# A change to a kernel

A Trainium2 kernel in Tile. Each change is traced through the code before it is run; then its result is given, and at the end why.

## The inputs

From the reference program:

~~~python
kernel_name = 'mk_xattn_ffn_d2_seqx_r4_0a30f8'
~~~

The reference program's inputs, by name, type and shape:

~~~text
x: float32 [16, 112, 256]
ctx_1024: float32 [16, 375, 256]
mask_BxS_bk1: bool [16, 112]
L0_xattn_Wq: float32 [256, 1024]
L0_xattn_Wk: float32 [256, 1024]
L0_xattn_Wv: float32 [256, 1024]
L0_xattn_Wo: float32 [1024, 256]
L0_xattn_bo: float32 [256]
L0_ffn_gate_w: float32 [2, 256]
L0_ffn_w1: float32 [2, 256, 1024]
L0_ffn_b1: float32 [2, 1024]
L0_ffn_w2: float32 [2, 1024, 256]
L0_ffn_b2: float32 [2, 256]
L0_ffn_sw1: float32 [256, 1024]
L0_ffn_sb1: float32 [1024]
L0_ffn_sw2: float32 [1024, 256]
L0_ffn_sb2: float32 [256]
L1_ffn_weight_int8: int8 [256, 256]
L1_ffn_weight_scale: float32 [256, 1]
L1_ffn_bias: float32 [256]
~~~

## The kernel

This version passes the check below.

~~~python
from collections import deque
from contextlib import ExitStack
import concourse.bass as bass
import concourse.tile as tile
from concourse import bass_isa, mybir
from concourse._compat import with_exitstack
from concourse.masks import make_identity
F32 = mybir.dt.float32
I32 = mybir.dt.int32
BF16 = mybir.dt.bfloat16
I8 = mybir.dt.int8
U8 = mybir.dt.uint8
AF = mybir.ActivationFunctionType
ALU = mybir.AluOpType
AX = mybir.AxisListType
PSUM = bass.MemoryType.PSUM
P = 128
B, S, D = 16, 112, 256
SK = 375
KC, NKC = 125, 3
H, DH = 16, 64
INNER = H * DH
HID = 1024
DC = D // P
MC = INNER // P
FC = HID // P
GB = 2
NG = B // GB
GT = GB * S
EPS_LN = 1e-5
EPS_Q = 1e-5
NEG_BIG = 1e9
QSCALE = DH ** -0.5
ESCALE = D ** -0.5
ROUND = 1.5 * 2.0**23
UN = 4
UD = INNER // UN
WARM = 4
RSQRT_SEED = 0x5F3759DF
@with_exitstack
def tile_kernel(
    ctx: ExitStack,
    tc: tile.TileContext,
    x,
    ctx_in,
    mask_t,
    wq,
    wk,
    wv,
    wo,
    bo,
    gate_wt,
    w1,
    b1_t,
    w2,
    b2_t,
    sw1,
    sb1_t,
    sw2,
    sb2_t,
    wi8_t,
    wscale,
    bias,
    out,
):
    nc = tc.nc
    ctx.enter_context(tc.manual_schedule())
    wpool = ctx.enter_context(tc.tile_pool(name="weights", bufs=1))
    const = ctx.enter_context(tc.tile_pool(name="const", bufs=1))
    ctxp = ctx.enter_context(tc.tile_pool(name="ctx", bufs=5))
    tmp = ctx.enter_context(tc.tile_pool(name="tmp", bufs=2))
    small = ctx.enter_context(tc.tile_pool(name="small", bufs=4))
    first_att = ExitStack()
    awpool = first_att.enter_context(tc.tile_pool(name="att_weights", bufs=1))
    act = first_att.enter_context(tc.tile_pool(name="act", bufs=2))
    ps_sc = ctx.enter_context(tc.tile_pool(name="ps_sc", bufs=2, space=PSUM))
    ps_pp = ctx.enter_context(tc.tile_pool(name="ps_pp", bufs=1, space=PSUM))
    ps_gen = ctx.enter_context(tc.tile_pool(name="ps_gen", bufs=3, space=PSUM))
    def gen(name):
        return ps_gen.tile([P, 512], F32, tag="gen", name=name)
    def turned(name):
        return ps_pp.tile([P, 512], F32, tag="pp", name=name)
    xall = const.tile([S, B, D], F32, tag="x", name="x")
    xs = [xall[:, b, :] for b in range(B)]
    ctx_nat = {}
    def load_ctx(b, again=False):
        t = ctxp.tile([KC, NKC, D], F32, tag="ctx_nat", name=f"ctx{b}_{int(again)}", bufs=3)
        nc.sync.dma_start(out=t, in_=ctx_in[b].rearrange("(c p) d -> p c d", p=KC))
        ctx_nat[b] = t
    def weight(src, name, dma, parts=1, pool=wpool):
        rows, cols = src.shape
        t = pool.tile([P, rows // P, cols], F32, tag=name, name=name)
        view = src.rearrange("(c p) n -> p c n", p=P)
        step = cols // parts
        for i in range(parts):
            sl = slice(i * step, (i + 1) * step)
            dma.dma_start(out=t[:, :, sl], in_=view[:, :, sl])
        return t
    t = ctxp.tile([KC, NKC, D], F32, tag="ctx_nat", name="ctx0_0", bufs=3)
    view = ctx_in[0].rearrange("(c p) d -> p c d", p=KC)
    nc.scalar.dma_start(out=t[:S], in_=view[:S])
    nc.sync.dma_start(out=xall[:, 0:2, :], in_=x[0:2].rearrange("b s d -> s b d"))
    nc.sync.dma_start(out=t[S:], in_=view[S:])
    ctx_nat[0] = t
    ones = const.tile([1, P], F32, tag="ones", name="ones")
    nc.vector.memset(ones, 1.0)
    nc.scalar.activation(ones[:, 0:1], ones[:, 1:2], AF.Identity)
    first_w = {
        n: awpool.tile([P, DC, INNER], F32, tag=n, name=n) for n in ("wk", "wq", "wv")
    }
    for k in range(UN):
        sl = slice(k * UD, (k + 1) * UD)
        for n, src, dma in (("wk", wk, nc.sync), ("wq", wq, nc.scalar), ("wv", wv, nc.sync)):
            dma.dma_start(
                out=first_w[n][:, :, sl], in_=src.rearrange("(c p) n -> p c n", p=P)[:, :, sl]
            )
        if k == 1:
            load_ctx(1)
    wk_sb, wq_sb, wv_sb = (first_w[n] for n in ("wk", "wq", "wv"))
    nc.sync.dma_start(out=xall[:, 2:4, :], in_=x[2:4].rearrange("b s d -> s b d"))
    wo_sb = weight(wo, "wo", nc.sync, 1, awpool)
    nc.sync.dma_start(out=xall[:, 4:, :], in_=x[4:].rearrange("b s d -> s b d"))
    sw1_sb = weight(sw1, "sw1", nc.sync)
    sw2_sb = weight(sw2, "sw2", nc.sync)
    w1_sb = [None, None]
    w2_sb = [None, None]
    for e in (1, 0):
        w1_sb[e] = weight(w1[e], f"w1_{e}", nc.sync)
        w2_sb[e] = weight(w2[e], f"w2_{e}", nc.sync)
    idle = tmp.tile([P, SK], F32, tag="e", name="idle", bufs=2)
    nc.vector.memset(idle, 0.0)
    pi = gen("pi")
    for _ in range(WARM):
        nc.tensor.matmul(pi[:, :SK], idle[:, :P], idle, start=True, stop=True)
    ident = const.tile([P, P], F32, tag="ident", name="ident")
    make_identity(nc, ident)
    def row_to_all(src, name):
        t = const.tile([S, D], F32, tag=name, name=name)
        nc.gpsimd.dma_start(out=t, in_=src.partition_broadcast(S))
        return t
    def small_const(src, name, dtype=F32):
        t = const.tile(list(src.shape), dtype, tag=name, name=name)
        nc.gpsimd.dma_start(out=t, in_=src)
        return t
    bo_bc = row_to_all(bo, "bo")
    gw_sb = small_const(gate_wt, "gate")
    b1_sb = small_const(b1_t, "b1")
    sb1_sb = small_const(sb1_t, "sb1")
    b2_sb = small_const(b2_t, "b2")
    sb2_sb = small_const(sb2_t, "sb2")
    mask_sb = small_const(mask_t, "mask", I32)
    ws_bc = row_to_all(wscale, "wscale")
    bias_bc = row_to_all(bias, "bias")
    wi8_sb = tmp.tile([P, DC, D // 4], I32, tag="m1", name="wi8")
    nc.gpsimd.dma_start(out=wi8_sb, in_=wi8_t.rearrange("(c p) n -> p c n", p=P))
    b2sum = const.tile([P, DC], F32, tag="b2sum", name="b2sum")
    negb = const.tile([S, B], F32, tag="negb", name="negb")
    wi_sb = const.tile([P, DC, D], BF16, tag="wi", name="wi")
    def late_constants():
        nc.vector.tensor_tensor(b2sum, b2_sb[:, 0, :], b2_sb[:, 1, :], ALU.add)
        nc.vector.tensor_tensor(b2sum, b2sum, sb2_sb, ALU.add)
        nc.vector.tensor_scalar(negb, mask_sb.bitcast(U8), 1.0, NEG_BIG, ALU.subtract, ALU.mult)
        nc.vector.tensor_copy(wi_sb, wi8_sb.bitcast(I8))
    waiting = deque()
    def pump(count):
        while waiting and count:
            waiting.popleft()()
            count -= 1
    def later(f):
        waiting.append(f)
    def finish(key):
        while key in open_chains:
            waiting.popleft()()
    open_chains = set()
    def chain(key, steps):
        open_chains.add(key)
        steps = list(steps)
        for f in steps[:-1]:
            later(f)
        def end():
            steps[-1]()
            open_chains.discard(key)
        later(end)
    def rsqrt(v, y, n, name):
        t = small.tile([S, n], F32, tag=f"rs_t{n}", name=f"t_{name}")
        w = small.tile([S, n], F32, tag=f"rs_w{n}", name=f"w_{name}")
        steps = [
            lambda: nc.vector.tensor_scalar(
                y.bitcast(I32), v.bitcast(I32), 1, None, ALU.logical_shift_right
            ),
            lambda: nc.vector.tensor_scalar(
                y.bitcast(I32), y.bitcast(I32), -1.0, float(RSQRT_SEED), ALU.mult, ALU.add
            ),
            lambda: nc.vector.tensor_scalar(w, v, -0.5, None, ALU.mult),
        ]
        for _ in range(3):
            if n == 1:
                steps.append(lambda: nc.vector.scalar_tensor_tensor(t, y, w, y, ALU.mult, ALU.mult))
            else:
                steps.append(lambda: nc.vector.tensor_tensor(t, y, y, ALU.mult))
                steps.append(lambda: nc.vector.tensor_tensor(t, t, w, ALU.mult))
            steps.append(
                lambda: nc.vector.scalar_tensor_tensor(y, t, 1.5, y, ALU.add, ALU.mult)
            )
        return steps
    normed = {}
    def norm(bs, name):
        n = len(bs)
        mv = small.tile([S, n, 2], F32, tag=f"mv{n}", name=f"mv_{name}_{bs[0]}")
        v = small.tile([S, n], F32, tag=f"var{n}", name=f"var_{name}_{bs[0]}")
        y = small.tile([S, n], F32, tag=f"rs_y{n}", name=f"y_{name}_{bs[0]}")
        steps = []
        for i, b in enumerate(bs):
            st = small.tile([S, 6], F32, tag="bn", name=f"bn_{name}_{b}")
            steps.append(lambda st=st, b=b: nc.vector.bn_stats(st, xs[b]))
            steps.append(lambda st=st, i=i: nc.vector.bn_aggr(mv[:, i, :], st))
        steps.append(
            lambda: nc.vector.tensor_scalar(v, mv[:, :, 1], EPS_LN, None, ALU.add)
        )
        steps += rsqrt(v, y, n, f"{name}_{bs[0]}")
        def rows(b, i):
            xn = tmp.tile([S, D], F32, tag="xn", name=f"xn_{name}_{b}", bufs=4)
            nc.vector.tensor_scalar(
                xn, xs[b], mv[:, i, 0:1], y[:, i : i + 1], ALU.subtract, ALU.mult
            )
            normed[name, b] = xn
        return steps + [lambda b=b, i=i: rows(b, i) for i, b in enumerate(bs)]
    def transposed(dst, src, name):
        pt = gen(f"pt_{name}")
        for c in range(DC):
            nc.tensor.transpose(
                pt[:, c * S : (c + 1) * S], src[:, c * P : (c + 1) * P], ident[:S, :S]
            )
        nc.scalar.copy(dst, pt[:, : DC * S].rearrange("p (c s) -> p c s", c=DC))
    ctxT, kT, vv, qT, xT0 = {}, {}, {}, {}, {}
    def ctxT_part(b, dc):
        if dc == 0:
            ctxT[b] = ctxp.tile([P, DC, SK], F32, tag="ctxT", name=f"ctxT{b}")
        pt = gen(f"pc_{b}_{dc}")
        for c in range(NKC):
            nc.tensor.transpose(
                pt[:, c * KC : (c + 1) * KC],
                ctx_nat[b][:, c, dc * P : (dc + 1) * P],
                ident[:KC, :KC],
            )
        if b == 0:
            nc.scalar.copy(ctxT[b][:, dc, :], pt[:, :SK])
        else:
            nc.vector.tensor_copy(ctxT[b][:, dc, :], pt[:, :SK])
    def make_kT(b, m, on_act):
        pk = gen(f"pk_{b}_{m}")
        for dc in range(DC):
            nc.tensor.matmul(
                pk[:, :SK],
                wk_sb[:, dc, m * P : (m + 1) * P],
                ctxT[b][:, dc, :],
                start=(dc == 0),
                stop=(dc == DC - 1),
            )
        t = act.tile([P, SK], F32, tag="kT", name=f"kT_{b}_{m}", bufs=2)
        if on_act:
            nc.scalar.copy(t, pk[:, :SK])
        else:
            nc.vector.tensor_copy(t, pk[:, :SK])
        kT[b, m] = t
    def make_v(b, k, cs):
        if cs[0] == 0:
            vv[b, k] = act.tile([KC, NKC, UD], F32, tag="v", name=f"v_{b}_{k}", bufs=1)
        pv = gen(f"pv_{b}_{k}_{cs[0]}")
        for n, c in enumerate(cs):
            for dc in range(DC):
                nc.tensor.matmul(
                    pv[:KC, n * UD : (n + 1) * UD],
                    ctxT[b][:, dc, c * KC : (c + 1) * KC],
                    wv_sb[:, dc, k * UD : (k + 1) * UD],
                    start=(dc == 0),
                    stop=(dc == DC - 1),
                )
        n = len(cs)
        nc.vector.tensor_copy(
            vv[b, k][:, cs[0] : cs[0] + n, :],
            pv[:KC, : n * UD].rearrange("p (c n) -> p c n", c=n),
        )
    def q_norm(g, at_once=False):
        bs = list(range(g * GB, (g + 1) * GB))
        steps = norm(bs, "l0")
        steps.append(
            lambda: [nc.gpsimd.tensor_tensor(xs[b], xs[b], bo_bc, ALU.add) for b in bs]
        )
        chain(("l0", g), steps)
        if at_once:
            finish(("l0", g))
    def q_turn(g, i):
        finish(("l0", g))
        if i == 0:
            xT0[g] = act.tile([P, DC, GT], F32, tag="xT0", name=f"xT0_{g}", bufs=1)
        transposed(
            xT0[g][:, :, i * S : (i + 1) * S], normed["l0", g * GB + i], f"x0_{g}_{i}"
        )
    def make_q(g, m):
        pq = gen(f"pq_{g}_{m}")
        for dc in range(DC):
            nc.tensor.matmul(
                pq[:, :GT],
                wq_sb[:, dc, m * P : (m + 1) * P],
                xT0[g][:, dc, :],
                start=(dc == 0),
                stop=(dc == DC - 1),
            )
        t = act.tile([P, GT], F32, tag="qT", name=f"qT_{g}_{m}", bufs=MC + 2)
        if m % 2:
            nc.vector.tensor_scalar(t, pq[:, :GT], QSCALE, None, ALU.mult)
        else:
            nc.scalar.mul(t, pq[:, :GT], QSCALE)
        qT[g, m] = t
    probs, pTs, oT = {}, {}, {}
    soft = {}
    def scores(u):
        b, k = divmod(u, UN)
        g, i = divmod(b, GB)
        for j2 in range(2):
            m = 2 * k + j2
            sc = ps_sc.tile([P, 2, 512], F32, tag="sc", name=f"sc_{b}_{m}")
            for j in range(2):
                r = slice(j * DH, (j + 1) * DH)
                nc.tensor.matmul(
                    sc[:S, j, :SK],
                    qT[g, m][r, i * S : (i + 1) * S],
                    kT[b, m][r, :],
                    start=True,
                    stop=True,
                )
            nmax = small.tile([S, 2], F32, tag="nmax", name=f"nmax_{b}_{m}")
            nc.vector.tensor_reduce(nmax, sc[:S, :, :SK], AX.X, ALU.max, negate=True)
            soft[u, j2] = (sc, nmax)
        probs[u] = []
    def exps(u, j2):
        sc, nmax = soft.pop((u, j2))
        den = small.tile([S, 2], F32, tag="den", name=f"den_{u}_{j2}")
        for j in range(2):
            p = act.tile([S, SK], F32, tag="p", name=f"p_{u}_{j2}_{j}", bufs=8)
            nc.scalar.activation(
                p, sc[:S, j, :SK], AF.Exp, bias=nmax[:, j : j + 1], accum_out=den[:, j : j + 1]
            )
            probs[u].append(p)
        soft[u, j2] = den
    def divide(u, j2):
        den = soft.pop((u, j2))
        rden = small.tile([S, 2], F32, tag="rden", name=f"rden_{u}_{j2}")
        nc.vector.reciprocal(rden, den)
        for j in range(2):
            p = probs[u][2 * j2 + j]
            nc.gpsimd.tensor_scalar(p, p, rden[:, j : j + 1], None, ALU.mult)
    def probs_T(p, name, on_act, pool, tag, bufs):
        pt = turned(f"pp_{name}")
        for c in range(NKC):
            nc.tensor.transpose(
                pt[:KC, c * S : (c + 1) * S], p[:, c * KC : (c + 1) * KC], ident[:S, :S]
            )
        t = pool.tile([KC, NKC * S], F32, tag=tag, name=f"pT_{name}", bufs=bufs)
        if on_act:
            nc.scalar.copy(t, pt[:KC, : NKC * S])
        else:
            nc.vector.tensor_copy(t, pt[:KC, : NKC * S])
        return t
    def unit_T(u, h):
        b, k = divmod(u, UN)
        pTs[u, h] = probs_T(probs[u][h], f"{b}_{k}_{h}", h >= 1, act, "pT", 4)
    def weighted(u):
        b, k = divmod(u, UN)
        if k == 0:
            oT[b] = act.tile([P, MC, S], F32, tag="oT", name=f"oT_{b}", bufs=1)
        pa = gen(f"pa_{b}_{k}")
        for j2 in range(2):
            for c in range(NKC):
                for j in range(2):
                    h = 2 * j2 + j
                    nc.tensor.matmul(
                        pa[j * DH : (j + 1) * DH, j2 * S : (j2 + 1) * S],
                        vv[b, k][:, c, h * DH : (h + 1) * DH],
                        pTs[u, h][:, c * S : (c + 1) * S],
                        start=(c == 0),
                        stop=(c == NKC - 1),
                    )
        nc.vector.tensor_copy(
            oT[b][:, 2 * k : 2 * k + 2, :],
            pa[:, : 2 * S].rearrange("p (c s) -> p c s", c=2),
        )
    ffn_in, masked = {}, {}
    def attention_out(b):
        po = gen(f"po_{b}")
        for m in range(MC):
            nc.tensor.matmul(
                po[:S, :D], oT[b][:, m, :], wo_sb[:, m, :], start=(m == 0), stop=(m == MC - 1)
            )
        nc.vector.tensor_tensor(xs[b], po[:S, :D], xs[b], ALU.add)
        chain(("l1", b), norm([b], "l1"))
    def ffn_turn(b):
        g, i = divmod(b, GB)
        if i == 0:
            ffn_in[g] = [
                tmp.tile([P, DC, GT], F32, tag=f"ffn_x{k}", name=f"ffn_x{k}_{g}") for k in range(2)
            ]
        finish(("l1", b))
        transposed(ffn_in[g][0][:, :, i * S : (i + 1) * S], normed["l1", b], f"x1_{b}")
    def gate(b):
        g, i = divmod(b, GB)
        xT, m1T = ffn_in[g]
        sl = slice(i * S, (i + 1) * S)
        pg = gen(f"pg_{b}")
        for dc in range(DC):
            nc.tensor.matmul(
                pg[:S, :2], xT[:, dc, sl], gw_sb[:, dc, :], start=(dc == 0), stop=(dc == DC - 1)
            )
        gs = small.tile([S, 2], F32, tag="gs", name=f"gs_{b}")
        nc.vector.tensor_copy(gs, pg[:S, :2])
        second = small.tile([S, 1], F32, tag="second", name=f"second_{b}")
        nc.vector.tensor_tensor(second, gs[:, 1:2], gs[:, 0:1], ALU.is_gt)
        m1 = tmp.tile([S, D], F32, tag="m1", name=f"m1_{b}")
        nc.gpsimd.tensor_scalar(m1, normed["l1", b], second, None, ALU.mult)
        masked[b] = m1
    def ffn_turn_masked(b):
        g, i = divmod(b, GB)
        transposed(ffn_in[g][1][:, :, i * S : (i + 1) * S], masked[b], f"m1_{b}")
    class Experts:
        def __init__(self, g):
            self.g, self.n, self.before = g, 0, None
            self.acc = None
            xT, m1T = ffn_in[g]
            self.steps = []
            for k, (src, wa, ba, wb) in enumerate(
                (
                    (xT, sw1_sb, sb1_sb, sw2_sb),
                    (m1T, w1_sb[1], b1_sb[:, 1, :], w2_sb[1]),
                    (xT, w1_sb[0], b1_sb[:, 0, :], w2_sb[0]),
                )
            ):
                self.steps += [(k, f, src, wa, ba, wb) for f in range(FC)]
        def second_layer(self, n, hT):
            _, f, _, _, _, wb = self.steps[n]
            for dc in range(DC):
                nc.tensor.matmul(
                    self.acc[:, dc, :GT],
                    wb[:, f, dc * P : (dc + 1) * P],
                    hT,
                    start=(n == 0),
                    stop=(n == len(self.steps) - 1),
                )
        def run(self, count):
            g = self.g
            if self.acc is None:
                self.acc = ps_sc.tile([P, 2, 512], F32, tag="sc", name=f"acc_{g}")
            for _ in range(count):
                n = self.n
                if n == len(self.steps):
                    return
                k, f, src, wa, ba, wb = self.steps[n]
                if k == 2 and f == 0:
                    xT, m1T = ffn_in[g]
                    nc.gpsimd.tensor_tensor(xT, xT, m1T, ALU.subtract)
                ph = gen(f"ph_{g}_{n}")
                for dc in range(DC):
                    nc.tensor.matmul(
                        ph[:, :GT],
                        wa[:, dc, f * P : (f + 1) * P],
                        src[:, dc, :],
                        start=(dc == 0),
                        stop=(dc == DC - 1),
                    )
                hT = tmp.tile([P, GT], F32, tag="hT", name=f"hT_{g}_{n}", bufs=3)
                if n % 2:
                    nc.vector.tensor_scalar(hT, ph[:, :GT], ba[:, f : f + 1], 0.0, ALU.add, ALU.max)
                else:
                    nc.scalar.activation(hT, ph[:, :GT], AF.Relu, bias=ba[:, f : f + 1])
                pump(1 + n % 2)
                if self.before is not None:
                    self.second_layer(n - 1, self.before)
                self.before = hT
                self.n += 1
        def end(self):
            g = self.g
            self.second_layer(len(self.steps) - 1, self.before)
            yT = []
            for dc in range(DC):
                t = tmp.tile([P, GT], F32, tag="yT", name=f"yT_{g}_{dc}")
                nc.scalar.activation(t, self.acc[:, dc, :GT], AF.Identity, bias=b2sum[:, dc : dc + 1])
                yT.append(t)
            self.yT = yT
        def add(self):
            g, yT = self.g, self.yT
            for i in range(GB):
                b = g * GB + i
                py = gen(f"py_{b}")
                for dc in range(DC):
                    nc.tensor.transpose(
                        py[:S, dc * P : (dc + 1) * P], yT[dc][:, i * S : (i + 1) * S], ident
                    )
                nc.vector.tensor_tensor(xs[b], py[:S, :D], xs[b], ALU.add)
            for i in range(GB):
                chain(("l2", g * GB + i), norm([g * GB + i], "l2"))
    xT2, es, rdens, aT = {}, {}, {}, {}
    def second_1(b):
        xT2[b] = tmp.tile([P, DC, S], F32, tag="xT2", name=f"xT2_{b}")
        finish(("l2", b))
        transposed(xT2[b], normed["l2", b], f"x2_{b}")
    def second_2(b):
        pe = gen(f"pe_{b}")
        for dc in range(DC):
            nc.tensor.matmul(
                pe[:S, :SK], xT2[b][:, dc, :], ctxT[b][:, dc, :], start=(dc == 0), stop=(dc == DC - 1)
            )
        e = tmp.tile([S, SK], F32, tag="e", name=f"e_{b}", bufs=2)
        nc.vector.tensor_scalar(e, pe[:S, :SK], ESCALE, negb[:, b : b + 1], ALU.mult, ALU.add)
        nmax = small.tile([S, 1], F32, tag="nmax2", name=f"nmax2_{b}")
        nc.vector.tensor_reduce(nmax, e, AX.X, ALU.max, negate=True)
        den = small.tile([S, 1], F32, tag="den2", name=f"den2_{b}")
        nc.scalar.activation(e, e, AF.Exp, bias=nmax, accum_out=den)
        rdens[b] = den
        es[b] = e
    def second_3(b):
        aT[b] = probs_T(es[b], f"l2_{b}", b % 2 == 0, tmp, "aT", 2)
    def second_4(b):
        pa = gen(f"pa2_{b}")
        for c in range(NKC):
            nc.tensor.matmul(
                pa[:S, :D],
                aT[b][:, c * S : (c + 1) * S],
                ctx_nat[b][:, c, :],
                start=(c == 0),
                stop=(c == NKC - 1),
            )
        rden = small.tile([S, 1], F32, tag="rden2", name=f"rden2_{b}")
        nc.vector.reciprocal(rden, rdens[b])
        nc.vector.scalar_tensor_tensor(xs[b], pa[:S, :D], rden, xs[b], ALU.mult, ALU.add)
    amax = const.tile([S, B], F32, tag="amax", name="amax")
    x3T = const.tile([P, B, DC, S], F32, tag="x3T", name="x3T")
    def third_norm(bs):
        chain(("l3", bs[0]), norm(bs, "l3"))
    def third(bs):
        finish(("l3", bs[0]))
        for b in bs:
            transposed(x3T[:, b, :, :], normed["l3", b], f"x3_{b}")
        for b in bs:
            nc.vector.tensor_reduce(
                amax[:, b : b + 1], normed["l3", b], AX.X, ALU.max, apply_absolute_value=True
            )
            nc.gpsimd.tensor_tensor(xs[b], xs[b], bias_bc, ALU.add)
    NU = B * UN
    extra = [[] for _ in range(NU + 8)]
    middle = [[] for _ in range(NU + 8)]
    def at(u, f, *a):
        extra[u].append((f, a))
    def mid(u, f, *a):
        middle[u].append((f, a))
    for b in range(B):
        u0 = b * UN
        if b + 1 < B:
            at(u0, ctxT_part, b + 1, 0)
            at(u0 + 1, ctxT_part, b + 1, 1)
        if b + 2 < B:
            at(u0 + 2, load_ctx, b + 2)
        at(u0 + UN + 1, attention_out, b)
        at(u0 + UN + 2, ffn_turn, b)
        mid(u0 + UN + 3, gate, b)
        if b % GB < GB - 1:
            at(u0 + UN + 3, ffn_turn_masked, b)
    GU = GB * UN
    for g in range(NG - 1):
        at(g * GU + 2, q_norm, g + 1)
        for i in range(GB):
            mid(g * GU + 4, q_turn, g + 1, i)
        for k in range(UN):
            for m in (2 * k, 2 * k + 1):
                at((g + 1) * GU - UN + k, make_q, g + 1, m)
    for k in range(1, UN):
        for m in (2 * k, 2 * k + 1):
            mid(k - 1, make_q, 0, m)
    at(1, late_constants)
    experts = {}
    def block(g):
        experts[g] = Experts(g)
        experts[g].run(4)
        ffn_turn_masked(g * GB + GB - 1)
        experts[g].run(len(experts[g].steps))
        experts[g].end()
    def experts_add(g):
        experts[g].add()
    for g in range(NG - 2):
        u = (g + 1) * GU + UN - 1
        at(u, block, g)
        for i in range(GB):
            at(u, load_ctx, g * GB + i, True)
        mid(u + 1, experts_add, g)
        for i in range(GB):
            b = g * GB + i
            mid(u + 2 + i, second_1, b)
            at(u + 2 + i, second_2, b)
            mid(u + 3 + i, second_3, b)
            at(u + 3 + i, second_4, b)
            at(u + 3 + i, third_norm, [b])
            mid(u + 5 + i, third, [b])
    q_norm(0, True)
    for dc in range(DC):
        ctxT_part(0, dc)
    make_kT(0, 0, True)
    make_kT(0, 1, True)
    for i in range(GB):
        q_turn(0, i)
    for m in range(2):
        make_q(0, m)
    blocks = {(g + 1) * GU + UN - 1 for g in range(NG - 2)}
    def unit(u, work=None):
        nb, nk = divmod(u + 1, UN)
        vb, vk = divmod(u - 1, UN)
        has_s = u < NU
        has_k = u + 1 < NU
        has_p = 0 <= u - 1 < NU
        has_w = u >= 2 and u - 2 < NU
        after_block = u - 1 in blocks
        if has_w and after_block:
            weighted(u - 2)
        if has_s:
            scores(u)
            exps(u, 0)
            exps(u, 1)
        if has_w and not after_block:
            weighted(u - 2)
        pump(3)
        if has_k:
            make_kT(nb, 2 * nk, False)
        if has_p:
            unit_T(u - 1, 0)
        if has_s:
            divide(u, 0)
        pump(3)
        if has_p:
            make_v(vb, vk, (0, 1))
            unit_T(u - 1, 1)
        pump(5)
        for f, a in middle[u]:
            f(*a)
        if has_s:
            divide(u, 1)
        if work:
            work()
        pump(4)
        if has_k:
            make_kT(nb, 2 * nk + 1, True)
        if has_p:
            unit_T(u - 1, 2)
            make_v(vb, vk, (2,))
        pump(4)
        if has_p and u in blocks:
            unit_T(u - 1, 3)
        for f, a in extra[u]:
            f(*a)
            pump(2)
        if has_p and u not in blocks:
            unit_T(u - 1, 3)
    g6, g7 = NG - 2, NG - 1
    for i in range(GB):
        at(NU - 3, load_ctx, g6 * GB + i, True)
    for u in range(NU):
        unit(u)
    first = Experts(g6)
    first.run(2)
    ffn_turn_masked(g6 * GB + GB - 1)
    for u in range(NU, NU + UN):
        unit(u, lambda: first.run(3))
        first.run(3)
    first.end()
    for i in range(GB):
        load_ctx(g7 * GB + i, True)
    first_att.close()
    fin = ctx.enter_context(tc.tile_pool(name="final", bufs=1))
    last = Experts(g7)
    last.run(1)
    first.add()
    last.run(3)
    ffn_turn_masked(B - 1)
    b0, b1 = g6 * GB, g7 * GB
    work = [
        lambda: second_1(b0),
        lambda: (second_2(b0), second_1(b0 + 1)),
        lambda: second_3(b0),
        lambda: (second_4(b0), second_2(b0 + 1)),
        lambda: (second_3(b0 + 1), third_norm([b0])),
        lambda: second_4(b0 + 1),
        lambda: (third([b0]), third_norm([b0 + 1])),
        lambda: None,
        lambda: third([b0 + 1]),
    ]
    for f in work:
        last.run(2)
        f()
    last.run(len(last.steps))
    last.end()
    last.add()
    pump(len(waiting))
    for f in (second_1, second_2, second_3, second_4):
        for i in range(GB):
            f(b1 + i)
    third_norm([b1, b1 + 1])
    third([b1, b1 + 1])
    amax1 = const.tile([S, 1], F32, tag="amax1", name="amax1")
    nc.vector.tensor_reduce(amax1, amax, AX.X, ALU.max)
    pm = gen("pm")
    nc.tensor.transpose(pm[:1, :S], amax1, ident[:S, :S])
    top = const.tile([1, 1], F32, tag="top", name="top")
    nc.vector.tensor_reduce(top, pm[:1, :S], AX.X, ALU.max)
    pb = gen("pb")
    nc.tensor.matmul(pb[:, :1], ones, top, start=True, stop=True)
    xscale = const.tile([P, 1], F32, tag="xscale", name="xscale")
    nc.vector.tensor_scalar(xscale, pb[:, :1], 1.0 / 127.0, EPS_Q, ALU.mult, ALU.max)
    rscale = const.tile([P, 1], F32, tag="rscale", name="rscale")
    nc.vector.reciprocal(rscale, xscale)
    wsx = fin.tile([S, 2, D], F32, tag="wsx", name="wsx")
    for j in range(2):
        nc.gpsimd.tensor_scalar(wsx[:, j, :], ws_bc, xscale[:S, :], None, ALU.mult)
    pfs = {}
    def quantized(pair):
        t = x3T[:, 2 * pair : 2 * pair + 2, :, :]
        nc.vector.tensor_scalar(t, t, rscale, ROUND, ALU.mult, ALU.add)
        xi = fin.tile([P, 2, DC, S], BF16, tag="xi", name=f"xi_{pair}", bufs=3)
        nc.scalar.add(xi, t, -ROUND)
        pf = gen(f"pf_{pair}")
        for j in range(2):
            for c in range(DC):
                nc.tensor.matmul(
                    pf[:S, j * D : (j + 1) * D],
                    xi[:, j, c, :],
                    wi_sb[:, c, :],
                    start=(c == 0),
                    stop=(c == DC - 1),
                )
        pfs[pair] = pf
    def stored(pair):
        y = fin.tile([S, 2, D], F32, tag="y", name=f"y_{pair}", bufs=3)
        nc.vector.tensor_tensor(
            y, pfs[pair][:S, : 2 * D].rearrange("p (j d) -> p j d", j=2), wsx, ALU.mult
        )
        nc.gpsimd.tensor_tensor(y, y, xall[:, 2 * pair : 2 * pair + 2, :], ALU.add)
        nc.sync.dma_start(
            out=out[2 * pair : 2 * pair + 2].rearrange("b s d -> s b d"), in_=y
        )
    for pair in range(B // 2 + 1):
        if pair < B // 2:
            quantized(pair)
        if pair > 0:
            stored(pair - 1)
def kernel(**inputs):
    import numpy as np
    import concourse.bacc as bacc
    from concourse.bass_utils import run_bass_kernel_spmd
    def columns(a, lead):
        a = a.reshape(*lead, -1, P)
        return np.moveaxis(a, -1, 0)
    a = {k: np.asarray(v) for k, v in inputs.items()}
    laid = {
        "x": a["x"],
        "ctx": a["ctx_1024"],
        "mask_t": a["mask_BxS_bk1"].T,
        "wq": a["L0_xattn_Wq"],
        "wk": a["L0_xattn_Wk"],
        "wv": a["L0_xattn_Wv"],
        "wo": a["L0_xattn_Wo"],
        "bo": a["L0_xattn_bo"],
        "gate_wt": columns(a["L0_ffn_gate_w"], (2,)).transpose(0, 2, 1),
        "w1": a["L0_ffn_w1"],
        "b1_t": columns(a["L0_ffn_b1"], (2,)),
        "w2": a["L0_ffn_w2"],
        "b2_t": columns(a["L0_ffn_b2"], (2,)),
        "sw1": a["L0_ffn_sw1"],
        "sb1_t": columns(a["L0_ffn_sb1"], ()),
        "sw2": a["L0_ffn_sw2"],
        "sb2_t": columns(a["L0_ffn_sb2"], ()),
        "wi8_t": a["L1_ffn_weight_int8"].T,
        "wscale": a["L1_ffn_weight_scale"].reshape(-1),
        "bias": a["L1_ffn_bias"],
    }
    nc = bacc.Bacc("TRN2", target_bir_lowering=False, num_devices=1)
    arrays, args = {}, []
    for name, v in laid.items():
        v = np.ascontiguousarray(v)
        if v.dtype.itemsize == 1:
            v = v.view(np.int32)
        arrays[f"in_{name}"] = v
        args.append(
            nc.dram_tensor(f"in_{name}", v.shape, mybir.dt.from_np(v.dtype), kind="ExternalInput").ap()
        )
    out = nc.dram_tensor("out_0", (B, S, D), F32, kind="ExternalOutput").ap()
    with tile.TileContext(nc) as tc:
        tile_kernel(tc, *args, out)
    r = run_bass_kernel_spmd(nc, [arrays], core_ids=[0])
    return r.results[0]["out_0"]
~~~

## The check

Each version is built for the chip and then run in the instruction-level simulator with its race detector on. The run must end, and the outputs must be finite and agree with the reference within bounds. A version can fail by a data race, a semaphore race, a deadlock, NaN or inf, wrong values, a read of memory that it has not written, or a refusal by the build. The simulator fills memory that was never written with NaN and refuses most reads of bytes that still belong to an earlier tile. Tile gives a tile its slot at its first write; tiles of one tag take their slots in the order in which the code first writes them, while other ready work may be reordered; a deadlock over slots is found when the kernel is built.

## Change 1, to the kernel above

~~~diff
--- before.py
+++ after.py
@@ -35,6 +35,10 @@
 ROUND = 1.5 * 2.0**23
 UN = 4
 UD = INNER // UN
+UH = H // UN
+QB = S // 4
+KB = (SK + 31) // 32
+KP = (P, P, SK - 2 * P)
 WARM = 4
 RSQRT_SEED = 0x5F3759DF
 @with_exitstack
@@ -74,12 +78,9 @@
     awpool = first_att.enter_context(tc.tile_pool(name="att_weights", bufs=1))
     act = first_att.enter_context(tc.tile_pool(name="act", bufs=2))
     ps_sc = ctx.enter_context(tc.tile_pool(name="ps_sc", bufs=2, space=PSUM))
-    ps_pp = ctx.enter_context(tc.tile_pool(name="ps_pp", bufs=1, space=PSUM))
-    ps_gen = ctx.enter_context(tc.tile_pool(name="ps_gen", bufs=3, space=PSUM))
+    ps_gen = ctx.enter_context(tc.tile_pool(name="ps_gen", bufs=4, space=PSUM))
     def gen(name):
         return ps_gen.tile([P, 512], F32, tag="gen", name=name)
-    def turned(name):
-        return ps_pp.tile([P, 512], F32, tag="pp", name=name)
     xall = const.tile([S, B, D], F32, tag="x", name="x")
     xs = [xall[:, b, :] for b in range(B)]
     ctx_nat = {}
@@ -127,8 +128,18 @@
     for e in (1, 0):
         w1_sb[e] = weight(w1[e], f"w1_{e}", nc.sync)
         w2_sb[e] = weight(w2[e], f"w2_{e}", nc.sync)
-    idle = tmp.tile([P, SK], F32, tag="e", name="idle", bufs=2)
+    idle = tmp.tile([P, SK], F32, tag="e", name="idle", bufs=1)
     nc.vector.memset(idle, 0.0)
+    qT_places = [
+        act.tile([P, GB * P], F32, tag=f"qT{i}", name=f"qT{i}", bufs=1) for i in range(MC + 2)
+    ]
+    p_places = [
+        act.tile([P, KB * 32], F32, tag=f"p{i}", name=f"p{i}", bufs=1) for i in range(2 * UH - 1)
+    ]
+    for t in qT_places:
+        nc.vector.memset(t, 0.0)
+    for t in p_places:
+        nc.vector.memset(t[:, SK:], 0.0)
     pi = gen("pi")
     for _ in range(WARM):
         nc.tensor.matmul(pi[:, :SK], idle[:, :P], idle, start=True, stop=True)
@@ -151,7 +162,7 @@
     mask_sb = small_const(mask_t, "mask", I32)
     ws_bc = row_to_all(wscale, "wscale")
     bias_bc = row_to_all(bias, "bias")
-    wi8_sb = tmp.tile([P, DC, D // 4], I32, tag="m1", name="wi8")
+    wi8_sb = tmp.tile([P, DC, D // 4], I32, tag="m1", name="wi8", bufs=1)
     nc.gpsimd.dma_start(out=wi8_sb, in_=wi8_t.rearrange("(c p) n -> p c n", p=P))
     b2sum = const.tile([P, DC], F32, tag="b2sum", name="b2sum")
     negb = const.tile([S, B], F32, tag="negb", name="negb")
@@ -265,22 +276,24 @@
         kT[b, m] = t
     def make_v(b, k, cs):
         if cs[0] == 0:
-            vv[b, k] = act.tile([KC, NKC, UD], F32, tag="v", name=f"v_{b}_{k}", bufs=1)
+            vv[b, k] = act.tile([P, NKC, UD], F32, tag="v", name=f"v_{b}_{k}", bufs=1)
         pv = gen(f"pv_{b}_{k}_{cs[0]}")
         for n, c in enumerate(cs):
             for dc in range(DC):
                 nc.tensor.matmul(
-                    pv[:KC, n * UD : (n + 1) * UD],
-                    ctxT[b][:, dc, c * KC : (c + 1) * KC],
+                    pv[: KP[c], n * UD : (n + 1) * UD],
+                    ctxT[b][:, dc, c * P : c * P + KP[c]],
                     wv_sb[:, dc, k * UD : (k + 1) * UD],
                     start=(dc == 0),
                     stop=(dc == DC - 1),
                 )
-        n = len(cs)
-        nc.vector.tensor_copy(
-            vv[b, k][:, cs[0] : cs[0] + n, :],
-            pv[:KC, : n * UD].rearrange("p (c n) -> p c n", c=n),
-        )
+        n, kp = len(cs), KP[cs[0]]
+        to = vv[b, k][:kp, cs[0] : cs[0] + n, :]
+        of = pv[:kp, : n * UD].rearrange("p (c n) -> p c n", c=n)
+        if cs[0] == 0:
+            nc.scalar.copy(to, of)
+        else:
+            nc.vector.tensor_copy(to, of)
     def q_norm(g, at_once=False):
         bs = list(range(g * GB, (g + 1) * GB))
         steps = norm(bs, "l0")
@@ -307,11 +320,13 @@
                 start=(dc == 0),
                 stop=(dc == DC - 1),
             )
-        t = act.tile([P, GT], F32, tag="qT", name=f"qT_{g}_{m}", bufs=MC + 2)
+        t = qT_places[(g * MC + m) % len(qT_places)]
+        to = t.rearrange("p (a q) -> p a q", q=32)[:, :, :QB]
+        of = pq[:, :GT].rearrange("p (a q) -> p a q", q=QB)
         if m % 2:
-            nc.vector.tensor_scalar(t, pq[:, :GT], QSCALE, None, ALU.mult)
+            nc.vector.tensor_scalar(to, of, QSCALE, None, ALU.mult)
         else:
-            nc.scalar.mul(t, pq[:, :GT], QSCALE)
+            nc.scalar.mul(to, of, QSCALE)
         qT[g, m] = t
     probs, pTs, oT = {}, {}, {}
     soft = {}
@@ -324,35 +339,35 @@
             for j in range(2):
                 r = slice(j * DH, (j + 1) * DH)
                 nc.tensor.matmul(
-                    sc[:S, j, :SK],
-                    qT[g, m][r, i * S : (i + 1) * S],
+                    sc[:, j, :SK],
+                    qT[g, m][r, i * P : (i + 1) * P],
                     kT[b, m][r, :],
                     start=True,
                     stop=True,
                 )
-            nmax = small.tile([S, 2], F32, tag="nmax", name=f"nmax_{b}_{m}")
-            nc.vector.tensor_reduce(nmax, sc[:S, :, :SK], AX.X, ALU.max, negate=True)
+            nmax = small.tile([P, 2], F32, tag="nmax", name=f"nmax_{b}_{m}")
+            nc.vector.tensor_reduce(nmax, sc[:, :, :SK], AX.X, ALU.max, negate=True)
             soft[u, j2] = (sc, nmax)
         probs[u] = []
     def exps(u, j2):
         sc, nmax = soft.pop((u, j2))
-        den = small.tile([S, 2], F32, tag="den", name=f"den_{u}_{j2}")
+        den = small.tile([P, 2], F32, tag="den", name=f"den_{u}_{j2}")
         for j in range(2):
-            p = act.tile([S, SK], F32, tag="p", name=f"p_{u}_{j2}_{j}", bufs=8)
+            p = p_places[(u * UH + 2 * j2 + j) % len(p_places)]
             nc.scalar.activation(
-                p, sc[:S, j, :SK], AF.Exp, bias=nmax[:, j : j + 1], accum_out=den[:, j : j + 1]
+                p[:, :SK], sc[:, j, :SK], AF.Exp, bias=nmax[:, j : j + 1], accum_out=den[:, j : j + 1]
             )
             probs[u].append(p)
         soft[u, j2] = den
     def divide(u, j2):
         den = soft.pop((u, j2))
-        rden = small.tile([S, 2], F32, tag="rden", name=f"rden_{u}_{j2}")
+        rden = small.tile([P, 2], F32, tag="rden", name=f"rden_{u}_{j2}")
         nc.vector.reciprocal(rden, den)
         for j in range(2):
-            p = probs[u][2 * j2 + j]
+            p = probs[u][2 * j2 + j][:, :SK]
             nc.gpsimd.tensor_scalar(p, p, rden[:, j : j + 1], None, ALU.mult)
     def probs_T(p, name, on_act, pool, tag, bufs):
-        pt = turned(f"pp_{name}")
+        pt = gen(f"pp_{name}")
         for c in range(NKC):
             nc.tensor.transpose(
                 pt[:KC, c * S : (c + 1) * S], p[:, c * KC : (c + 1) * KC], ident[:S, :S]
@@ -363,22 +378,39 @@
         else:
             nc.vector.tensor_copy(t, pt[:KC, : NKC * S])
         return t
+    blocked = {}
     def unit_T(u, h):
-        b, k = divmod(u, UN)
-        pTs[u, h] = probs_T(probs[u][h], f"{b}_{k}_{h}", h >= 1, act, "pT", 4)
+        if h == 0:
+            blocked[u] = act.tile([P, KB, UH * 32], F32, tag="blk", name=f"blk_{u}", bufs=1)
+        nc.vector.transpose(
+            blocked[u][:, :, h * 32 : (h + 1) * 32],
+            probs[u][h].rearrange("p (n k) -> p n k", k=32),
+        )
+    def unit_move(u):
+        pT = act.tile([P, NKC, 4, UH * 32], F32, tag="pT", name=f"pT_{u}")
+        of = blocked.pop(u).rearrange("p (c m) q -> p c m q", m=4)
+        for m in range(4):
+            for i in range(4):
+                nc.sync.dma_start(
+                    out=pT[m * 32 : (m + 1) * 32, :, i, :], in_=of[i * 32 : (i + 1) * 32, :, m, :]
+                )
+        pTs[u] = pT
     def weighted(u):
         b, k = divmod(u, UN)
         if k == 0:
             oT[b] = act.tile([P, MC, S], F32, tag="oT", name=f"oT_{b}", bufs=1)
         pa = gen(f"pa_{b}_{k}")
+        pT = pTs.pop(u)
         for j2 in range(2):
             for c in range(NKC):
                 for j in range(2):
                     h = 2 * j2 + j
                     nc.tensor.matmul(
-                        pa[j * DH : (j + 1) * DH, j2 * S : (j2 + 1) * S],
-                        vv[b, k][:, c, h * DH : (h + 1) * DH],
-                        pTs[u, h][:, c * S : (c + 1) * S],
+                        pa[j * DH : (j + 1) * DH, j2 * S : (j2 + 1) * S].rearrange(
+                            "p (i q) -> p i q", q=QB
+                        ),
+                        vv[b, k][: KP[c], c, h * DH : (h + 1) * DH],
+                        pT[: KP[c], c, :, h * 32 : h * 32 + QB],
                         start=(c == 0),
                         stop=(c == NKC - 1),
                     )
@@ -399,7 +431,8 @@
         g, i = divmod(b, GB)
         if i == 0:
             ffn_in[g] = [
-                tmp.tile([P, DC, GT], F32, tag=f"ffn_x{k}", name=f"ffn_x{k}_{g}") for k in range(2)
+                tmp.tile([P, DC, GT], F32, tag=f"ffn_x{k}", name=f"ffn_x{k}_{g}", bufs=1)
+                for k in range(2)
             ]
         finish(("l1", b))
         transposed(ffn_in[g][0][:, :, i * S : (i + 1) * S], normed["l1", b], f"x1_{b}")
@@ -416,7 +449,7 @@
         nc.vector.tensor_copy(gs, pg[:S, :2])
         second = small.tile([S, 1], F32, tag="second", name=f"second_{b}")
         nc.vector.tensor_tensor(second, gs[:, 1:2], gs[:, 0:1], ALU.is_gt)
-        m1 = tmp.tile([S, D], F32, tag="m1", name=f"m1_{b}")
+        m1 = tmp.tile([S, D], F32, tag="m1", name=f"m1_{b}", bufs=1)
         nc.gpsimd.tensor_scalar(m1, normed["l1", b], second, None, ALU.mult)
         masked[b] = m1
     def ffn_turn_masked(b):
@@ -467,7 +500,7 @@
                         start=(dc == 0),
                         stop=(dc == DC - 1),
                     )
-                hT = tmp.tile([P, GT], F32, tag="hT", name=f"hT_{g}_{n}", bufs=3)
+                hT = tmp.tile([P, GT], F32, tag="hT", name=f"hT_{g}_{n}", bufs=2)
                 if n % 2:
                     nc.vector.tensor_scalar(hT, ph[:, :GT], ba[:, f : f + 1], 0.0, ALU.add, ALU.max)
                 else:
@@ -500,7 +533,7 @@
                 chain(("l2", g * GB + i), norm([g * GB + i], "l2"))
     xT2, es, rdens, aT = {}, {}, {}, {}
     def second_1(b):
-        xT2[b] = tmp.tile([P, DC, S], F32, tag="xT2", name=f"xT2_{b}")
+        xT2[b] = tmp.tile([P, DC, S], F32, tag="xT2", name=f"xT2_{b}", bufs=1)
         finish(("l2", b))
         transposed(xT2[b], normed["l2", b], f"x2_{b}")
     def second_2(b):
@@ -509,7 +542,7 @@
             nc.tensor.matmul(
                 pe[:S, :SK], xT2[b][:, dc, :], ctxT[b][:, dc, :], start=(dc == 0), stop=(dc == DC - 1)
             )
-        e = tmp.tile([S, SK], F32, tag="e", name=f"e_{b}", bufs=2)
+        e = tmp.tile([S, SK], F32, tag="e", name=f"e_{b}", bufs=1)
         nc.vector.tensor_scalar(e, pe[:S, :SK], ESCALE, negb[:, b : b + 1], ALU.mult, ALU.add)
         nmax = small.tile([S, 1], F32, tag="nmax2", name=f"nmax2_{b}")
         nc.vector.tensor_reduce(nmax, e, AX.X, ALU.max, negate=True)
@@ -518,7 +551,7 @@
         rdens[b] = den
         es[b] = e
     def second_3(b):
-        aT[b] = probs_T(es[b], f"l2_{b}", b % 2 == 0, tmp, "aT", 2)
+        aT[b] = probs_T(es[b], f"l2_{b}", b % 2 == 0, tmp, "aT", 1)
     def second_4(b):
         pa = gen(f"pa2_{b}")
         for c in range(NKC):
@@ -559,11 +592,11 @@
             at(u0 + 1, ctxT_part, b + 1, 1)
         if b + 2 < B:
             at(u0 + 2, load_ctx, b + 2)
-        at(u0 + UN + 1, attention_out, b)
-        at(u0 + UN + 2, ffn_turn, b)
-        mid(u0 + UN + 3, gate, b)
+        at(u0 + UN + 2, attention_out, b)
+        at(u0 + UN + 3, ffn_turn, b)
+        mid(u0 + UN + 4, gate, b)
         if b % GB < GB - 1:
-            at(u0 + UN + 3, ffn_turn_masked, b)
+            at(u0 + UN + 4, ffn_turn_masked, b)
     GU = GB * UN
     for g in range(NG - 1):
         at(g * GU + 2, q_norm, g + 1)
@@ -586,7 +619,7 @@
     def experts_add(g):
         experts[g].add()
     for g in range(NG - 2):
-        u = (g + 1) * GU + UN - 1
+        u = (g + 1) * GU + UN
         at(u, block, g)
         for i in range(GB):
             at(u, load_ctx, g * GB + i, True)
@@ -608,35 +641,40 @@
         q_turn(0, i)
     for m in range(2):
         make_q(0, m)
-    blocks = {(g + 1) * GU + UN - 1 for g in range(NG - 2)}
+    blocks = {(g + 1) * GU + UN for g in range(NG - 2)}
     def unit(u, work=None):
         nb, nk = divmod(u + 1, UN)
-        vb, vk = divmod(u - 1, UN)
+        vb, vk = divmod(u - 2, UN)
         has_s = u < NU
         has_k = u + 1 < NU
-        has_p = 0 <= u - 1 < NU
-        has_w = u >= 2 and u - 2 < NU
+        has_t = 0 <= u - 1 < NU
+        has_v = 0 <= u - 2 < NU
+        has_w = 0 <= u - 3 < NU
         after_block = u - 1 in blocks
         if has_w and after_block:
-            weighted(u - 2)
+            weighted(u - 3)
+        if has_t:
+            unit_T(u - 1, 0)
+            unit_T(u - 1, 1)
         if has_s:
             scores(u)
             exps(u, 0)
             exps(u, 1)
         if has_w and not after_block:
-            weighted(u - 2)
+            weighted(u - 3)
+        if has_t:
+            unit_T(u - 1, 2)
+            unit_T(u - 1, 3)
+            unit_move(u - 1)
         pump(3)
         if has_k:
-            make_kT(nb, 2 * nk, False)
-        if has_p:
-            unit_T(u - 1, 0)
+            make_kT(nb, 2 * nk, True)
         if has_s:
             divide(u, 0)
         pump(3)
-        if has_p:
+        if has_v:
             make_v(vb, vk, (0, 1))
-            unit_T(u - 1, 1)
-        pump(5)
+        pump(4)
         for f, a in middle[u]:
             f(*a)
         if has_s:
@@ -646,17 +684,12 @@
         pump(4)
         if has_k:
             make_kT(nb, 2 * nk + 1, True)
-        if has_p:
-            unit_T(u - 1, 2)
+        if has_v:
             make_v(vb, vk, (2,))
         pump(4)
-        if has_p and u in blocks:
-            unit_T(u - 1, 3)
         for f, a in extra[u]:
             f(*a)
             pump(2)
-        if has_p and u not in blocks:
-            unit_T(u - 1, 3)
     g6, g7 = NG - 2, NG - 1
     for i in range(GB):
         at(NU - 3, load_ctx, g6 * GB + i, True)
@@ -665,9 +698,10 @@
     first = Experts(g6)
     first.run(2)
     ffn_turn_masked(g6 * GB + GB - 1)
-    for u in range(NU, NU + UN):
-        unit(u, lambda: first.run(3))
-        first.run(3)
+    for u in range(NU, NU + UN + 1):
+        unit(u, lambda: first.run(2))
+        first.run(2)
+    first.run(len(first.steps))
     first.end()
     for i in range(GB):
         load_ctx(g7 * GB + i, True)
~~~

### Trace

1. The diff in order.
- Constants: `UH=4`, `QB=28`, `KB=12`, `KP=(128,128,119)`.
- PSUM: pool `ps_pp` goes, `gen` grows from 3 to 4 slots.
- New persistent tiles `qT_places` (10 of [128,256]) and `p_places` (7 of [128,384]), with memsets.
- Tag bufs drop: `e`, `m1`, `ffn_x0`, `ffn_x1`, `xT2`, `aT` to 1, `hT` to 2.
- `make_v` uses key chunks of 128/128/119; `make_q` writes a 28-in-32 layout; scores, exps and divide use 128 rows.
- `probs_T` takes `gen`; `unit_T` becomes a VectorE transpose into `blk`, and `unit_move` makes 16 DMAs into `pT` (bufs 2).
- `weighted` reads `pT` through new views.
- Schedule: weighted, attention_out, ffn_turn, gate and block move one unit later; the tail runs units 64..68.

2. PSUM. `sc` is [P,2,512] F32, two banks, bufs 2: 4 banks. `gen` takes 4 banks. The total is 8, and the Trainium skill's page on PSUM gives 8 per partition. Closed.

3. SBUF, bytes per partition.
- weights: 6×8192 = 49152.
- const: x 16384, x3T 14336, ones and ident 1024, three rows 3072, wi 1024, small ones about 512: 36352.
- ctx: 9216 + 5×3008 = 24256.
- tmp: e 1504, m1 1024, xn 4096, ffn_x 3584, hT 1792, yT 1792, xT2 896, aT 1344: 16032.
- small: 19 tags×4×32 = 2432.
- att_weights: 32768.
- act: kT 3008, v 3072, xT0 1792, qT 10240, p 10752, blk 6144, pT 12288, oT 3584: 50880.

The sum is 211872. The Trainium skill's SBUF page gives about 208 KiB usable, 212992. It fits by about 1,000 bytes, provided padding is 32 bytes.

4. Query layout. `of` is 224 columns as 8×28; `to` is 256 columns as 8×32 cut to 28. Shapes agree. Columns 28..31 of each 32 keep the memset zero, so their score rows are 0, the max is 0, each exp is 1 and den is 375: finite. `qT[g, m][r, i*P:(i+1)*P]` gives 128 stationary columns, legal.
Reuse: place (8g+m)%10. `make_q(g+1,2k)` in unit 8g+4+k overwrites (g,2k-2), last read by scores in unit 8g+4+k-1. Closed.

5. p places. Unit u takes (4u..4u+3)%7. Place 4u+3 equals 4(u-1), which is head 0 of unit u-1; `unit_T(u - 1, 0)` stands before `exps(u, 1)`. The others differ. Columns 375..383 come from `nc.vector.memset(t[:, SK:], 0.0)`. Every byte the transpose reads is written.

6. Transpose and move. 32×32 blocks give blocked[32i+k, n, 32h+q] = p_h[32i+q, 32n+k]. With n = 4c+m the DMAs place key 128c+32m+k at partition 32m+k, chunk c. Both sides are [32,3,128]. `pT[: KP[c], c, :, h*32 : h*32+QB]` is [K,4,28], matching the output view `(i q)`. v chunks follow the same key numbering, and chunk 2 stops at 119, so unwritten v rows are not read. Values agree.

7. Pipeline order in unit u: weighted(u-3), then unit_move(u-1), then make_v(u-2). v has one slot: v(u-3), built in unit u-1, is read before make_v(u-2) writes. pT has two: the slot of u-3 is read before move(u-1). blk: the transposes of unit u wait for the DMAs of u-2 issued in unit u-1. Weighted(4b+3) falls in unit 4b+6, ahead of `attention_out` there; oT of b+1 starts in unit 4b+7. Closed.

8. ctx slots after the block shift. Loads run c4(unit 10), r0, r1(12), c5(14), c6(18), r2, r3(20). c6 needs r0, whose last read is second_4(0) in unit 15; r3 needs c5, last read in unit 17. ctxT(5) in unit 16 needs ctxT(0), last read in unit 14. Order holds.

9. xn, four slots, written per group as l1 odd, l0 a, l0 b, l2 a, l2 b, l1 even, l3 a, l3 b. The write four later always follows the last read: l0 a follows gate(even), and l2 a follows third of b1. Closed.

10. m1 with one slot: gate(even) and its masked turn share a unit, as do gate(odd) and block. In the tail gate(13) is in unit 60 and its turn follows unit 63, before gate(14) in unit 64. Closed. For xT2, second_1(b+1) follows second_2(b) in the tuple order and by unit. e and aT: second_3(b) stands in middle of the unit, before second_2(b+1) in its extras; second_4(b) in unit u+3 precedes second_3(b+1) in unit u+4. Closed.

11. ffn_x with one slot: does the earlier group always finish before `ffn_turn` of the next group's even batch? Steady: ffn_turn(2g) is in unit 8g+7, and block(g-1) is in unit 8(g-1)+12 = 8g+4. For g=1: unit 15 against unit 12. Good. For g=6: b=12, unit 55, against block(5) in unit 52. Good.
For g=7: b=14, u0=56, `at(u0 + UN + 3, ffn_turn, b)` gives unit 63. Group 6 has no block, since `for g in range(NG - 2)` stops at 5. Its experts are `first = Experts(g6)`, which run after the loop over units 0..63. So the first write of `ffn_x0_7` stands before the first expert read of `ffn_x0_6`.

12. Can that write wait without harm? The single slot is freed only after the last reader of `ffn_x0_6`: steps 16..23 of `first`, where src is xT again, and the subtraction before them. The ScalarE copy in `transposed` must therefore wait for all 24 steps. Even steps of `first` use `nc.scalar.activation(hT, ...)`, placed later on ScalarE, which is FIFO.
Would reordering of ready work save it? In unit 64 the middle list runs `gate(14)`: `pg` is a gen tile whose first write is a matmul reading `ffn_x0_7`, so it waits on the copy. Before it `first` has only done `run(2)`. Every later `ph` of `first` is a gen tile first written after `pg`, so step 2 onward waits for `pg`, `pg` for `ffn_x0_7`, `ffn_x0_7` for step 23. The cycle closes under either ordering. With the two slots of the passing version, `ffn_x0_7` took the other slot.

13. The rest of the tail: gate(15) is in middle[68], inside range 64..68, and `first.run(len(first.steps))` completes the steps. These places add no earlier fault.

14. Weighing: layout, pipeline and the other reduced tags close; the space is tight but fits. The `ffn_x0` slot is a certain circular wait between group 7's input and group 6's experts, found while the kernel is built. The forecast is a deadlock over slots.

Verdict before the run: it deadlocks (chance of passing: 4 in 100).

### Result

The version deadlocked.

~~~text
DeadlockException: Deadlock detected!
Tile ffn_x0_7_8780 (needed by I-8785, InstTensorCopy from kernel.py::245) is waiting for a slot of tag 'ffn_x0' of pool 'tmp' (bufs=1); all of that tag's slots are held by ffn_x0_6_7944.
If the tiles on a line above must be live at the same time, raise bufs= for their tag or give some of them another tag.
  line 826, in kernel: with tile.TileContext(nc) as tc:
~~~

## Trying a fix

Steps 11 and 12 found it: `ffn_x0_7` waits for the single slot held by `ffn_x0_6`. The same slip awaits `ffn_x1_7`, written in unit 64 before step 16's subtraction, and `xT2`, `e` and `aT`, whose final loops interleave batches 14 and 15.

~~~diff
--- before.py
+++ after.py
@@ -432,5 +432,7 @@
         if i == 0:
             ffn_in[g] = [
-                tmp.tile([P, DC, GT], F32, tag=f"ffn_x{k}", name=f"ffn_x{k}_{g}", bufs=1)
+                act.tile([P, DC, GT], F32, tag="xT0", name=f"ffn_x{k}_{g}", bufs=1)
+                if k == 0 and g == NG - 2
+                else tmp.tile([P, DC, GT], F32, tag=f"ffn_x{k}", name=f"ffn_x{k}_{g}", bufs=1)
                 for k in range(2)
             ]
@@ -594,8 +596,14 @@
             at(u0 + 2, load_ctx, b + 2)
         at(u0 + UN + 2, attention_out, b)
-        at(u0 + UN + 3, ffn_turn, b)
+        if b == B - 2 * GB:
+            mid(u0 + UN + 4, ffn_turn, b)
+        else:
+            at(u0 + UN + 3, ffn_turn, b)
         mid(u0 + UN + 4, gate, b)
         if b % GB < GB - 1:
-            at(u0 + UN + 4, ffn_turn_masked, b)
+            if b == B - GB:
+                mid(u0 + 2 * UN + 4, ffn_turn_masked, b)
+            else:
+                at(u0 + UN + 4, ffn_turn_masked, b)
     GU = GB * UN
     for g in range(NG - 1):
@@ -732,6 +740,6 @@
     last.add()
     pump(len(waiting))
-    for f in (second_1, second_2, second_3, second_4):
-        for i in range(GB):
+    for i in range(GB):
+        for f in (second_1, second_2, second_3, second_4):
             f(b1 + i)
     third_norm([b1, b1 + 1])
~~~

`ffn_x0_6` takes the `xT0` slot after `make_q(7, 7)` in unit 55, and its experts end before `act` closes. `ffn_turn_masked(14)` in unit 68 follows the subtraction and precedes `gate(15)`. The final loop finishes one batch before the next. No bytes are added: 211872 stay. The risk left is a value or race fault in the new transpose path that the deadlock hid. Chance of passing: 77 in 100.

The patched version passed the check.

The pass confirms that the patch cures the fault: in each slot that the patch touches, the last reader now comes first. The try says "The same slip awaits" `xT2`, `e` and `aT`; there the TensorE reads that free each slot wait for nothing behind the blocked write, so no circle closes. The new final loop adds order and gives up interleaving batches 14 and 15. No hunk was tested alone, nor the patched version on a chip.

## Why change 1 failed

The deciding rule comes from the check's statement: tiles of one tag are first written in the order in which the code writes them. Moving other ready work forward therefore cannot help, since later `gen` tiles stand behind `pg` of `gate(14)`. The passing kernel ran the same early `ffn_turn` safely because `tmp` gave the tag two slots: group 7 took the slot of group 5, whose block had ended.

On a chip. The build stops while the instructions are being ordered, so no program exists and nothing reaches a chip.

The trace in hindsight. Steps 11 and 12 decided it and hold: unit 63 for `ffn_turn(14)`, then the loop through `pg` back to the steps of `first`.

Step 14 says that the other reduced tags close, but `ffn_x1` has the same early write. `ffn_turn_masked(14)` in unit 64 first writes `ffn_x1_7` before steps 8 to 15 of `first` and the subtraction have read `ffn_x1_6`. Its ScalarE copy stands ahead of the later even steps' activations.

Step 10 is incomplete. It closes `xT2`, `e` and `aT` from the work list and the units and leaves out the last loop, `for f in (second_1, second_2, second_3, second_4):`. There second_1(15) stands before second_2(14), second_2(15) before second_3(14), and second_3(15) before second_4(14). The recount closes no circle: in each pair TensorE does its work for batch 15 into a `gen` tile and goes on to the reads of batch 14, which wait for nothing behind the blocked write.

Recounted: 211872 bytes against about 208 KiB leaves about 1,000, and the patch adds none. Step 3 rested on 32-byte padding, which it stated as a condition, and the patched version fitted. The layout of steps 4 to 6, untouched by the patch, gave values within bounds. No run named a second fault.

To carry over. When a tag's bufs is cut in a software-pipelined kernel, check the last groups apart from the steady loop: where a group leaves the schedule, compare in code order its last read with the first write of the tile that needs its slot next. Where the write comes first, follow the engine queues and the PSUM tiles between them: it deadlocks if the read waits for something behind the write.
